# A change to a kernel

A Trainium2 kernel in raw Bass. Each change is traced through the code before it is run; then its result is given, and at the end why.

## The inputs

The reference program's inputs, by name, type and shape:

~~~text
x: float32 [2, 256, 128]
ctx_1024: float32 [2, 512, 128]
L0_attn_sink_bias: float32 []
L0_attn_Wq: float32 [128, 128]
L0_attn_bq: float32 [128]
L0_attn_Wk: float32 [32, 128]
L0_attn_bk: float32 [32]
L0_attn_Wv: float32 [32, 128]
L0_attn_bv: float32 [32]
L0_attn_Wo: float32 [128, 128]
L0_attn_bo: float32 [128]
L0_xattn_Wq: float32 [128, 128]
L0_xattn_Wk: float32 [128, 128]
L0_xattn_Wv: float32 [128, 128]
L0_xattn_Wo: float32 [128, 128]
L0_ffn_router_weight: float32 [8, 128]
L0_ffn_router_bias: float32 [8]
L0_ffn_gate_up_proj: float32 [8, 128, 512]
L0_ffn_gate_up_bias: float32 [8, 512]
L0_ffn_down_proj: float32 [8, 256, 128]
L0_ffn_down_bias: float32 [8, 128]
~~~

## The kernel

This version passes the check below. Parts that the changes do not touch are left out, as marked.

~~~python
import numpy as np
import concourse.bass as bass
from concourse import mybir
from contextlib import ExitStack
P = 128
B, S, D = 2, 256, 128
T = B * S
NT = T // P
SK = 512
NKT = SK // P
H1, KV, HD1, WIN = 8, 2, 16, 32
H2, HD2 = 16, 8
NE, FI = 8, 256
NC = FI // P
TERMS = 6
SLOTS = 8
NPARTS = 3
NPAIR = H2 // 2
QUADS = 4
UNITS = B * QUADS
STEPS = 4 * UNITS
LAG2 = 8
LAGV = 2
RING = 4
LAST = STEPS + LAG2 + LAGV + 1
NX = B * NE
AHEAD = 4
FFN_FROM = STEPS
EPS = 1e-5
ONES2 = float(np.uint32(0x3F803F80).view(np.float32))
MASKED = -1e30
STRIP = (P, P + WIN)
HB = (4, 3)
VC = 2 * HD1
Q_PARTS = (0, 0, 0, 1, 1, 2)
K_PARTS = (0, 1, 2, 0, 1, 0)
PACK1 = dict(ident=P, wq=P, wk=P, wv=P, bq=1, bk=1, sink=1, head=H1, wo=P, bv=P, bo=D)
PACK2 = dict(wq=P, wk=P, wv=P, wo=P, wr=NE, br=NE, gub=4 * NE, iota=NE)
def columns(pack):
    at, out = 0, {}
    for name, n in pack.items():
        out[name] = (at, at + n)
        at += n
    return out, at
def build(nc, x, ctxT, pack1, pack2, maskc, gu, dn, db, out):
    fp32, bf16, u32 = mybir.dt.float32, mybir.dt.bfloat16, mybir.dt.uint32
    ALU, ACT, AX = mybir.AluOpType, mybir.ActivationFunctionType, mybir.AxisListType
    c1, n1 = columns(PACK1)
    c2, n2 = columns(PACK2)
    with ExitStack() as ctx:
        def sb(name, shape, dt=fp32):
            return ctx.enter_context(nc.sbuf_tensor(name, shape, dt))
        def sem(name):
            return ctx.enter_context(nc.semaphore(name))
        xs = sb("xs", [P, NT, D])
        xbo = sb("xbo", [P, NT, D])
        w1 = sb("w1", [P, n1])
        w2 = sb("w2", [P, n2])
        msk = sb("msk", [P, 4 * P + 3 * STRIP[1] + P], bf16)
        ctx_sb = sb("ctx_sb", [P, B * SK])
        db_sb = sb("db_sb", [NE, D])
        stats = sb("stats", [P, 3, NT, 6])
        mv = sb("mv", [P, 3, NT, 2])
        veps = sb("veps", [P, 3, NT])
        mhalf = sb("mhalf", [P, NT])
        rstd = sb("rstd", [P, 3, NT])
        xn = sb("xn", [P, 3, NT, D])
        xnT = sb("xnT", [P, 3, T])
        qT = sb("qT", [P, T])
        kT = sb("kT", [P, T])
        vpad = sb("vpad", [P, NT, H1, VC])
        vspill = sb("vspill", [WIN, B, H1, VC])
        negm1 = sb("negm1", [P, NT, H1])
        rmax1 = sb("rmax1", [P, NT, H1])
# ... lines 75 to 81 left out
        x1 = sb("x1", [P, NT, D])
# ... lines 83 to 100 left out
        x2 = sb("x2", [P, NT, D])
# ... lines 102 to 126 left out
        wcol = lambda name: w1[:, c1[name][0]:c1[name][1]]
        xcol = lambda name: w2[:, c2[name][0]:c2[name][1]]
        identf = wcol("ident")
        mask_at = (msk[:, 0:4 * P], msk[:, 4 * P:4 * P + 3 * STRIP[1]])
        identb = msk[:, 4 * P + 3 * STRIP[1]:]
        ps = ctx.enter_context(nc.psum_tensor("ps", [P, 8, 512], fp32))
        psb = lambda b: ps[:, b, :]
        d_x, d_w1, d_msk, d_ctx, d_w2, d_gu, d_dn = (sem(n) for n in
                                                     ("d_x", "d_w1", "d_msk", "d_ctx", "d_w2", "d_gu", "d_dn"))
# ... lines 136 to 140 left out
        ones_ready = sem("ones_ready")
        vzeroed = sem("vzeroed")
        chain = sem("chain")
        pchain = sem("pchain")
        kmid_ready = sem("kmid_ready")
        var_ready, rstd_ready, xn_ready, xbo_ready = sem("var_ready"), sem("rstd_ready"), sem("xn_ready"), sem("xbo_ready")
        xnT_ps, xnT_ready = sem("xnT_ps"), sem("xnT_ready")
        kv2_ps = sem("kv2_ps")
        khi_ready, kres_ready, kparts_ready, vaug_ready = (sem("khi_ready"), sem("kres_ready"), sem("kparts_ready"), sem("vaug_ready"))
        qkv1_ps = sem("qkv1_ps")
        qT_ready, kT_ready, kexp_ready, vpad_ready = sem("qT_ready"), sem("kT_ready"), sem("kexp_ready"), sem("vpad_ready")
        s1_ps, negm1_ready, p1_ready, esink_ready, pn1_ready = (sem("s1_ps"), sem("negm1_ready"), sem("p1_ready"), sem("esink_ready"), sem("pn1_ready"))
        spill_ready = sem("spill_ready")
        pT1_ps, pT1a_ready, pT1b_ready = sem("pT1_ps"), sem("pT1a_ready"), sem("pT1b_ready")
        q2_ps, qhi_ready, qres_ready, qparts_ready = sem("q2_ps"), sem("qhi_ready"), sem("qres_ready"), sem("qparts_ready")
        s2_ps, m2_ready = sem("s2_ps"), sem("m2_ready")
        gu3_ready, th_ready, u3_ready, bup_ready = sem("gu3_ready"), sem("th_ready"), sem("u3_ready"), sem("bup_ready")
        nmq_ready = sem("nmq_ready")
        m7_full, m7_read = sem("m7_full"), sem("m7_read")
# ... lines 160 to 166 left out
        turned_at = lambda g: (g - LAG2 - LAGV - 4) // 4 if g >= LAG2 + LAGV + 4 and (g - LAG2 - LAGV) % 4 == 0 else None
        def uses_at(g):
            out = [("o1", 3), ("y1", 3)] if g == 3 else []
            if g % 4 == 1 and 4 <= g < STEPS + 4:
                out.append(("maxima", g // 4 - 1))
            if turned_at(g) is not None:
                out.append(("outputs", turned_at(g)))
            return out + [u for at, u in ((5, ("xn2", 1)), (6, ("q2", 1)), (27, ("o2T", 0)), (28, ("y2", 0)), (31, ("xn3", 0)),
                                          (32, ("router", 0)), (35, ("cwT", 0)), (36, ("bias", 0))) if at == g]
        chunk_at = {**{FFN_FROM + n: n for n in range(NC * AHEAD)}, **{40:8,41:9,43:10}}
        CHUNKS_IN_STEPS = len(chunk_at)
        LATE = {11: ("o2T", 1), 12: ("y2", 1), 15: ("xn3", 1), 18: ("router", 1), 22: ("cwT", 1), 24: ("bias", 1)}
        Y2_CHUNK, ROUTER_CHUNK = (n for n in sorted(LATE) if LATE[n][0] in ("y2", "router"))
        USES = [("q1", 0), ("o1", 0), ("y1", 0), ("o1", 1), ("y1", 1), ("xn2", 0), ("q2", 0), ("o1", 2), ("y1", 2)] + [u for g in range(LAST + 1) for u in uses_at(g)] + [LATE[n] for n in sorted(LATE)]
        use = {u: k for k, u in enumerate(USES)}
        heads_of_bank = lambda k: [(i, min(i + HB[k], H1)) for i in range(0, H1, HB[k])]
        s1_bank = lambda t: (0, 2, 0, 4)[t]
        s2_bank = lambda g: 2 - 2 * (g % 2)
        M7 = 7
        unit = lambda u: (u // QUADS, u % QUADS)
        @block.sync
        def _(sp):
            sp.dma_start(xs[:, :, :], x.rearrange("(t p) d -> p t d", p=P)).then_inc(d_x, 16)
            sp.dma_start(w1[:, :], pack1).then_inc(d_w1, 16)
            sp.dma_start(msk[:, :], maskc).then_inc(d_msk, 16)
            sp.dma_start(gu_sb[:, :, :], gu.rearrange("e p n -> p e n")).then_inc(d_gu, 16)
            sp.dma_start(dn_sb[:, :, :, :], dn.rearrange("e (c p) d -> p e c d", p=P)).then_inc(d_dn, 16)
            sp.dma_start(db_sb[:, :], db).then_inc(d_dn, 16)
            sp.wait_ge(khi_ready, 2)
            sp.wait_ge(kmid_ready, 1)
            sp.wait_ge(kparts_ready, 4)
            sp.wait_ge(ones_ready, 1)
            for pair in range(NPAIR):
                sp.dma_start(kst[:, pair, :], kparts[2 * pair * HD2:2 * (pair + 1) * HD2, :, :]).then_inc(d_kst[pair // 2], 16)
            def stack_queries(b, pairs):
                sp.wait_ge(qparts_ready, 2 * (b + 1))
                sp.wait_ge(m7_read, use["q2", b] + 1)
                sp.wait_ge(ones_ready, 2)
                sp.wait_ge(zeroed, 4)
                for pair in pairs:
                    for s in range(2):
                        h = 2 * pair + s
                        sp.dma_start(qst[64 * s:64 * (s + 1), pair, b, s, :],
                                     qparts[h * HD2:(h + 1) * HD2, :, b * S:(b + 1) * S]).then_inc(d_qst[b * NPAIR + pair], 16)
            def stack_maxima(u):
                b, quad = unit(u)
                sp.wait_ge(m7_read, use["maxima", u] + 1)
                for s in range(2):
                    sp.dma_start(qst[64 * s + TERMS:64 * (s + 1):SLOTS, 2 * quad:2 * quad + 2, b, s, :],
                                 nmp[2 * HD2 * s:2 * HD2 * (s + 1), u % 2, :]).then_inc(d_nm[u], 16)
            stack_queries(0, range(NPAIR))
            stack_maxima(0)
            stack_maxima(1)
            stack_queries(1, range(0, 4))
            stack_maxima(2)
            stack_queries(1, range(4, NPAIR))
            for u in range(3, UNITS):
                stack_maxima(u)
            for b in range(B):
                sp.wait_ge(acc_ready, 2 * (b + 1))
                sp.dma_start(out[b * S:(b + 1) * S, :].rearrange("(t p) d -> p t d", p=P), acc[:, 2 * b:2 * b + 2, :]).then_inc(d_out, 16)
            sp.wait_ge(d_out, 16 * B)
        def split_max(pool, u):
            b, quad = unit(u)
            m = m2[:, 2 * b:2 * b + 2, 4 * quad:4 * quad + 4].rearrange("p i (g s) -> p i s g", s=2)
            k = u % 2
            pool.wait_ge(m2_ready, 4 * (u + 1))
            if u == 0:
                pool.wait_ge(ones_ready, 3)
            if u >= 2:
                pool.wait_ge(m7_full, use["maxima", u - 2] + 1)
            nc.gpsimd.tensor_scalar(nmf[:, :, :, :], m, -1.0, None, ALU.mult).then_inc(pchain, 1)
            pool.wait_ge(pchain, 4 * u + 1)
            nc.gpsimd.tensor_copy(nmq[:, k, :, :, 0, :], nmf[:, :, :, :]).then_inc(pchain, 1)
            pool.wait_ge(pchain, 4 * u + 2)
            nc.gpsimd.tensor_tensor(nmr[:, :, :, :], nmf[:, :, :, :], nmq[:, k, :, :, 0, :], ALU.subtract).then_inc(pchain, 1)
            pool.wait_ge(pchain, 4 * u + 3)
            nc.gpsimd.tensor_copy(nmq[:, k, :, :, 1, :], nmr[:, :, :, :]).then_inc(pchain, 1)
            pool.wait_ge(pchain, 4 * u + 4)
            nc.gpsimd.tensor_tensor(nmq[:, k, :, :, 2, :], nmr[:, :, :, :], nmq[:, k, :, :, 1, :], ALU.subtract).then_inc(nmq_ready, 1)
        def gate_times_up(pool, n):
            pool.wait_ge(g1_ready, n + 1)
            pool.wait_ge(u3_ready, n + 1)
            if n >= 2:
                pool.wait_ge(act_ready, n - 1)
            nc.gpsimd.tensor_tensor(gu3[:, n % 2, :], g1[:, n % 2, :], u3[:, n % 2, :], ALU.mult).then_inc(gu3_ready, 1)
        @block.gpsimd
        def _(pool):
            nc.gpsimd.memset(mhalf[:, :], -0.5).then_inc(zeroed, 1)
            nc.gpsimd.memset(vaug[:, :, :, :], 0.0).then_inc(zeroed, 1)
            pool.wait_ge(var_ready, 1)
            pool.wait_ge(zeroed, 2)
            nc.gpsimd.tensor_tensor(rstd[:, 0, :], veps[:, 0, :], mhalf[:, :], ALU.pow).then_inc(rstd_ready, 1)
            nc.gpsimd.memset(vaug[:, :, :, HD2:HD2 + 1], 1.0).then_inc(zeroed, 1)
            nc.gpsimd.memset(kparts[:, TERMS:SLOTS, :].rearrange("p a b -> p (a b)").bitcast(fp32), ONES2).then_inc(ones_ready, 1)
            nc.gpsimd.memset(qparts[:, TERMS:SLOTS, :].rearrange("p a b -> p (a b)").bitcast(fp32), 0.0).then_inc(ones_ready, 1)
            nc.gpsimd.memset(nmq[:, :, :, :, :, :].rearrange("p a b c d e -> p (a b c d e)").bitcast(fp32), 0.0).then_inc(ones_ready, 1)
            nc.gpsimd.memset(qst[:, :, :, :, :].rearrange("p a b c d -> p (a b c d)").bitcast(fp32), 0.0).then_inc(zeroed, 1)
            pool.wait_ge(d_x, 16)
            pool.wait_ge(d_w1, 16)
            nc.gpsimd.tensor_tensor(xbo[:, :, :], xs[:, :, :], wcol("bo").unsqueeze(1).to_broadcast([P, NT, D]), ALU.add).then_inc(xbo_ready, 1)
            pool.wait_ge(kres_ready, 1)
            nc.gpsimd.tensor_copy(kparts[:, 1, :], kres[:, :]).then_inc(kmid_ready, 1)
            nc.gpsimd.tensor_copy(kparts[:, 4, :], kres[:, :]).then_inc(kparts_ready, 1)
            pool.wait_ge(kmid_ready, 1)
            nc.gpsimd.tensor_tensor(kparts[:, 2, :], kres[:, :], kparts[:, 1, :], ALU.subtract).then_inc(kparts_ready, 1)
            pool.wait_ge(d_w2, 16)
            nc.gpsimd.tensor_scalar(bup[:, :], xcol("gub"), 1.0, None, ALU.add).then_inc(bup_ready, 1)
            for k, (n, b) in enumerate(((1, 0), (1, 1), (2, 0), (2, 1))):
                if k == 1:
                    split_max(pool, 0)
                if k == 2:
                    for u in range(1, UNITS - 1):
                        split_max(pool, u)
                if k == 3:
                    split_max(pool, UNITS - 1)
                    for chunk in range(Y2_CHUNK):
                        gate_times_up(pool, chunk)
                pool.wait_ge(var_ready, 2 + k)
                nc.gpsimd.tensor_tensor(rstd[:, n, 2 * b:2 * b + 2], veps[:, n, 2 * b:2 * b + 2], mhalf[:, 0:2], ALU.pow).then_inc(rstd_ready, 1)
            for n in range(Y2_CHUNK, NX * NC):
                gate_times_up(pool, n)
        @block.scalar
        def _(act):
            act.dma_start(ctx_sb[:, :], ctxT).then_inc(d_ctx, 16)
            act.dma_start(w2[:, :], pack2).then_inc(d_w2, 16)
            act.wait_ge(xnT_ps, 1)
            nc.scalar.activation(xnT[:, 0, :], psb(6), ACT.Copy).then_inc(xnT_ready, 1)
            act.wait_ge(qkv1_ps, 1)
            nc.scalar.activation(kT[:, :], psb(0), ACT.Identity, bias=wcol("bk")).then_inc(kT_ready, 1)
            def context_keys():
                act.wait_ge(kv2_ps, 1)
                for c in range(2):
                    nc.scalar.activation(kparts[:, 0, c * 512:(c + 1) * 512], psb(5 + c), ACT.Copy).then_inc(khi_ready, 1)
            def context_values():
                act.wait_ge(khi_ready, 2)
                for j, term in enumerate((3, 5)):
                    nc.scalar.activation(kparts[:, term, :], kparts[:, 0, :], ACT.Copy).then_inc(kparts_ready, 1)
                act.wait_ge(kv2_ps, 2)
                act.wait_ge(zeroed, 3)
                for c in range(2):
                    nc.scalar.activation(vaug[:, 4 * c:4 * c + 4, :, 0:HD2],
                                         psb(5 + c).rearrange("p (t h d) -> p t h d", t=4, d=HD2), ACT.Copy).then_inc(vaug_ready, 1)
            def softmax1(t):
                k = t % 2
                act.wait_ge(negm1_ready, t + 1)
                for i, (h0, h1) in enumerate(heads_of_bank(k)):
                    for h in range(h0, h1):
                        src = ps[:, s1_bank(t) + i, (h - h0) * STRIP[k]:(h - h0 + 1) * STRIP[k]]
                        if t >= 2 and h == 0:
                            act.wait_ge(pn1_ready, t - 1)
                        nc.scalar.activation(p1[:, k, h, 0:STRIP[k]], src, ACT.Exp, bias=negm1[:, t, h:h + 1],
                                             accum_out=sums1[:, t, h:h + 1]).then_inc(p1_ready, 1)
                nc.scalar.activation(esink[:, t, :], negm1[:, t, :], ACT.Exp, bias=wcol("sink")).then_inc(esink_ready, 1)
            def pT1_half(t):
                act.wait_ge(pT1_ps, t + 1)
                if t >= 2:
                    act.wait_ge(m7_full, use["o1", t - 2] + 1)
                nc.scalar.activation(pT1[:, t % 2, 0:4, :], psb(s1_bank(t)).rearrange("p (h q) -> p h q", h=4), ACT.Copy).then_inc(pT1a_ready, 1)
            def turn1(t):
                act.wait_ge(m7_full, use["o1", t] + 1)
                nc.scalar.activation(oT1[:, t % 2, :], ps[:, M7, 0:P], ACT.Copy).then_inc(m7_read, 1)
            def single(kind, b):
                k = use[kind, b]
                cols = slice(b * S, (b + 1) * S)
                if kind in ("xn2", "o2T", "xn3"):
                    dst = {"xn2": xnT[:, 1, cols], "o2T": o2T[:, cols], "xn3": xnT[:, 2, cols]}[kind]
                    act.wait_ge(m7_full, k + 1)
                    nc.scalar.activation(dst, ps[:, M7, 0:S], ACT.Copy).then_inc(m7_read, 1)
                if kind == "q2":
                    act.wait_ge(m7_full, k + 1)
                    nc.scalar.activation(qparts[:, 0:3, cols], ps[:, M7, 0:S].unsqueeze(1).to_broadcast([P, 3, S]), ACT.Copy).then_inc(qhi_ready, 1)
                if kind == "router":
                    act.wait_ge(lg_ready, b + 1)
                    nc.scalar.activation(ex[:, 2 * b:2 * b + 2, :], lg[:, 2 * b:2 * b + 2, :], ACT.Exp).then_inc(ex_ready, 1)
            softmax1(0)
# ... lines 343 to 355 left out
            def exponentials(g):
                if g >= RING:
                    act.wait_ge(pv_step, g - RING + 1)
                for pair in range(2):
                    n = 2 * g + pair
                    act.wait_ge(st_ps, n + 1)
                    nc.scalar.activation(pT2[:, g % RING, 2 * pair:2 * pair + 2, :],
                                         psb(4 + n % 2).rearrange("p (s q) -> p s q", s=2), ACT.Exp,
                                         scale=float(HD2) ** -0.5).then_inc(p2_ready, 1)
            def out_quad(u):
                act.wait_ge(pv_step, 4 * u + 4)
                if u >= 2:
                    act.wait_ge(m7_full, use["outputs", u - 2] + 1)
                nc.scalar.activation(oq[:, u % 2, :], ps[:, 6, 0:S], ACT.Copy).then_inc(oq_ready, 1)
            def max_rows(u):
                act.wait_ge(m7_full, use["maxima", u] + 1)
                if u >= 2:
                    act.wait_ge(d_nm[u - 2], 16 * 2)
                nc.scalar.activation(nmp[:, u % 2, :], ps[0:4 * HD2, M7, 0:S], ACT.Copy).then_inc(m7_read, 1)
            def expert_half(n):
                bias_u = bup[:, 4 * (n // NC % NE) + NC + n % NC:4 * (n // NC % NE) + NC + n % NC + 1]
                act.wait_ge(u_ps, n + 1)
                if n == 0:
                    act.wait_ge(bup_ready, 1)
                if n >= 2:
                    act.wait_ge(u3_ready, n - 1)
                nc.scalar.activation(u1[:, n % 2, :], ps[:, 2 + n % 2, 0:S], ACT.Identity, bias=bias_u).then_inc(u1_ready, 1)
                act.wait_ge(g1_ready, n + 1)
                if n >= 2:
                    act.wait_ge(act_ready, n - 1)
                nc.scalar.activation(th[:, n % 2, :], g1[:, n % 2, :], ACT.Tanh, scale=0.5 * 1.702).then_inc(th_ready, 1)
            for g in range(LAST + 1):
# ... lines 388 to 408 left out
        def _(dve):
            links = [0]
            def link(ins):
                links[0] += 1
                ins.then_inc(chain, 1)
                dve.wait_ge(chain, links[0])
            def moments(n, src, tiles):
                for t in tiles:
                    links[0] += 1
                    nc.vector.bn_stats(stats[:, n, t, :], src[:, t, :]).then_inc(chain, 1)
                dve.wait_ge(chain, links[0])
                for t in tiles:
                    last = nc.vector.bn_aggr(mv[:, n, t, :], stats[:, n, t, :])
                link(last)
                tt = slice(tiles[0], tiles[-1] + 1)
                nc.vector.tensor_scalar(veps[:, n, tt], mv[:, n, tt, 1], EPS, None, ALU.add).then_inc(var_ready, 1)
            def normalise(n, src, tiles, k):
                dve.wait_ge(rstd_ready, k)
                for t in tiles:
                    nc.vector.tensor_scalar(xn[:, n, t, :], src[:, t, :], mv[:, n, t, 0:1], rstd[:, n, t:t + 1],
                                            ALU.subtract, ALU.mult).then_inc(xn_ready, 1)
            tiles_of = lambda b: range(2 * b, 2 * b + 2)
            nc.vector.memset(vpad[:, :, :, :], 0.0).then_inc(vzeroed, 1)
            nc.vector.memset(vspill[:, :, :, :], 0.0).then_inc(vzeroed, 1)
            dve.wait_ge(d_x, 16)
            moments(0, xs, range(NT))
            normalise(0, xs, range(NT), 1)
            dve.wait_ge(d_w1, 16)
            dve.wait_ge(m7_full, use["q1", 0] + 1)
            nc.vector.tensor_scalar(qT[:, :], psb(M7), wcol("bq"), float(HD1) ** -0.5, ALU.add, ALU.mult).then_inc(m7_read, 1)
            dve.wait_ge(kT_ready, 1)
            def spread_keys(b):
                cols = slice(b * S, (b + 1) * S)
                for h in range(H1):
                    nc.vector.tensor_scalar(kexp[:, h, cols], kT[:, cols], w1[:, c1["head"][0] + h:c1["head"][0] + h + 1], None, ALU.mult).then_inc(kexp_ready, 1)
            by_pair = lambda v: v.rearrange("p h c -> p (h c)").rearrange("p (g k d) -> p g k d", k=4, d=HD1)[:, :, 0:4:3, :]
            rows = lambda v: v.rearrange("p (g r d) -> p g r d", r=2, d=HD1)
            spread_keys(0)
            dve.wait_ge(qkv1_ps, 2)
            dve.wait_ge(vzeroed, 2)
            for b in range(B):
                nc.vector.tensor_tensor(by_pair(vspill[:, b, :, :]), rows(ps[0:WIN, 2, b * P:(b + 1) * P]), rows(wcol("bv")[0:WIN]), ALU.add).then_inc(vpad_ready, 1)
            for t in range(NT):
                nc.vector.tensor_tensor(by_pair(vpad[:, t, :, :]), rows(ps[:, 5, t * P:(t + 1) * P]), rows(wcol("bv")), ALU.add).then_inc(vpad_ready, 1)
            def context_keys():
                dve.wait_ge(khi_ready, 2)
                link(nc.vector.tensor_tensor(kres[:, 0:512], psb(5), kparts[:, 0, 0:512], ALU.subtract))
                nc.vector.tensor_tensor(kres[:, 512:1024], psb(6), kparts[:, 0, 512:1024], ALU.subtract).then_inc(kres_ready, 1)
            def maxima1(t):
                k = t % 2
                dve.wait_ge(s1_ps, t + 1)
                if k == 0:
                    link(nc.vector.tensor_reduce(rmax1[:, t, :], ps[:, s1_bank(t):s1_bank(t) + 2, :].rearrange("p b (h j) -> p (b h) j", h=4), AX.X, ALU.max))
                else:
                    a = s1_bank(t)
                    nc.vector.tensor_reduce(rmax1[:, t, 0:6].rearrange("p (b h) -> p b h", b=2),
                                            ps[:, a:a + 2, 0:3 * STRIP[1]].rearrange("p b (h j) -> p b h j", h=3), AX.X, ALU.max)
                    link(nc.vector.tensor_reduce(rmax1[:, t, 6:8], ps[:, a + 2, 0:2 * STRIP[1]].rearrange("p (h j) -> p h j", h=2), AX.X, ALU.max))
                nc.vector.tensor_scalar(negm1[:, t, :], rmax1[:, t, :], wcol("sink"), -1.0, ALU.max, ALU.mult).then_inc(negm1_ready, 1)
            def normalise_p(t):
                k = t % 2
                dve.wait_ge(p1_ready, H1 * (t + 1))
                dve.wait_ge(esink_ready, t + 1)
                link(nc.vector.tensor_tensor(den1[:, t, :], sums1[:, t, :], esink[:, t, :], ALU.add))
                link(nc.vector.reciprocal(rden1[:, t, :], den1[:, t, :]))
                if t >= 2:
                    dve.wait_ge(pT1_ps, t - 1)
                nc.vector.tensor_tensor(pn1[:, k, :, 0:STRIP[k]], p1[:, k, :, 0:STRIP[k]],
                                        rden1[:, t, :].unsqueeze(2).to_broadcast([P, H1, STRIP[k]]), ALU.mult).then_inc(pn1_ready, 1)
                if k == 1:
                    dve.wait_ge(pn1_ready, t + 1)
                    if t == 3:
                        dve.wait_ge(m7_full, use["o1", 1] + 1)
                    nc.vector.transpose(pTs[:, :, :], pn1[0:WIN, 1, :, 0:WIN]).then_inc(spill_ready, 1)
            def pT1_half(t):
                dve.wait_ge(pT1_ps, t + 1)
                if t >= 2:
                    dve.wait_ge(m7_full, use["o1", t - 2] + 1)
                nc.vector.tensor_copy(pT1[:, t % 2, 4:8, :], psb(s1_bank(t) + 1).rearrange("p (h q) -> p h q", h=4)).then_inc(pT1b_ready, 1)
            def residual1(t):
                dve.wait_ge(m7_full, use["y1", t] + 1)
                dve.wait_ge(xbo_ready, 1)
                nc.vector.tensor_tensor(x1[:, t, :], ps[:, M7, P:2 * P], xbo[:, t, :], ALU.add).then_inc(m7_read, 1)
            def single(kind, b):
                k = use[kind, b]
                cols = slice(b * S, (b + 1) * S)
                tt = slice(2 * b, 2 * b + 2)
                if kind == "q2":
                    dve.wait_ge(qhi_ready, b + 1)
                    link(nc.vector.tensor_tensor(qres[:, cols], ps[:, M7, 0:S], qparts[:, 0, cols], ALU.subtract))
                    nc.vector.tensor_copy(qparts[:, 3, cols], qres[:, cols]).then_inc(qparts_ready, 1)
                    nc.vector.tensor_copy(qparts[:, 4, cols], qres[:, cols]).then_inc(qparts_ready, 1)
                    dve.wait_ge(qparts_ready, 2 * b + 1)
                    nc.vector.tensor_tensor(qparts[:, 5, cols], qres[:, cols], qparts[:, 3, cols], ALU.subtract).then_inc(m7_read, 1)
                if kind == "y2":
                    dve.wait_ge(m7_full, k + 1)
                    nc.vector.tensor_tensor(x2[:, tt, :], ps[:, M7, 0:S].rearrange("p (t d) -> p t d", t=2), x1[:, tt, :], ALU.add).then_inc(m7_read, 1)
                    dve.wait_ge(m7_read, k + 1)
                    moments(2, x2, tiles_of(b))
                if kind == "router":
                    dve.wait_ge(m7_full, k + 1)
                    br = xcol("br").unsqueeze(1).to_broadcast([P, 2, NE])
                    nc.vector.tensor_tensor(lg[:, tt, :], ps[:, M7, 0:2 * NE].rearrange("p (t e) -> p t e", e=NE), br, ALU.add).then_inc(m7_read, 1)
                    dve.wait_ge(m7_read, k + 1)
                    link(nc.vector.tensor_reduce(lmax[:, tt], lg[:, tt, :], AX.X, ALU.max))
                    nc.vector.tensor_tensor(lg[:, tt, :], lg[:, tt, :], lmax[:, tt].unsqueeze(2).to_broadcast([P, 2, NE]), ALU.subtract).then_inc(lg_ready, 1)
                if kind == "cwT":
                    dve.wait_ge(m7_full, k + 1)
                    nc.vector.tensor_copy(cwT[:, cols], ps[0:NE, M7, 0:S]).then_inc(m7_read, 1)
                if kind == "bias":
                    dve.wait_ge(m7_full, k + 1)
                    nc.vector.tensor_tensor(acc[:, tt, :], ps[:, M7, 0:S].rearrange("p (t d) -> p t d", t=2), x2[:, tt, :], ALU.add).then_inc(m7_read, 1)
            def top_two(b):
                tt = slice(2 * b, 2 * b + 2)
                dve.wait_ge(ex_ready, b + 1)
                link(nc.vector.tensor_reduce(esum[:, tt], ex[:, tt, :], AX.X, ALU.add))
                link(nc.vector.reciprocal(rsum[:, tt], esum[:, tt]))
                link(nc.vector.tensor_tensor(sc[:, tt, :], ex[:, tt, :], rsum[:, tt].unsqueeze(2).to_broadcast([P, 2, NE]), ALU.mult))
                for t in tiles_of(b):
                    last = nc.vector.max(top[:, t, :], sc[:, t, :])
                link(last)
                for t in tiles_of(b):
                    last = nc.vector.max_index(topi[:, t, :], top[:, t, :], sc[:, t, :])
                link(last)
                link(nc.vector.tensor_copy(topf[:, tt, :], topi[:, tt, :]))
                iota = xcol("iota").unsqueeze(1).to_broadcast([P, 2, NE])
                for k in range(2):
                    last = nc.vector.tensor_tensor(hit[:, k, tt, :], iota, topf[:, tt, k:k + 1].to_broadcast([P, 2, NE]), ALU.is_equal)
                link(last)
                for k in range(2):
                    last = nc.vector.tensor_tensor(hw[:, k, tt, :], hit[:, k, tt, :], top[:, tt, k:k + 1].to_broadcast([P, 2, NE]), ALU.mult)
                link(last)
                nc.vector.tensor_tensor(cw[:, tt, :], hw[:, 0, tt, :], hw[:, 1, tt, :], ALU.add).then_inc(cw_ready, 1)
                dve.wait_ge(cw_ready, b + 1)
                link(nc.vector.tensor_scalar(cwh[:, tt, :], cw[:, tt, :], 0.5, None, ALU.mult))
            maxima1(0)
            spread_keys(1)
            maxima1(1)
            context_keys()
            normalise_p(0)
            pT1_half(0)
            normalise_p(1)
            residual1(0)
            pT1_half(1)
            residual1(1)
            dve.wait_ge(m7_read, use["y1", 1] + 1)
            moments(1, x1, tiles_of(0))
            normalise(1, x1, tiles_of(0), 2)
            maxima1(2)
            single("q2", 0)
            def head_outputs(u):
                b, quad = unit(u)
                dve.wait_ge(m7_full, use["outputs", u] + 1)
                o = ps[:, M7, 0:S].rearrange("p (i k c) -> p i k c", i=2, c=32)
                link(nc.vector.reciprocal(rs2[:, 2 * b:2 * b + 2, 4 * quad:4 * quad + 4], o[:, :, :, HD2]))
                nc.vector.tensor_tensor(o2[:, 2 * b:2 * b + 2, 32 * quad:32 * quad + 32].rearrange("p i (k d) -> p i k d", d=HD2),
                                        o[:, :, :, 0:HD2],
                                        rs2[:, 2 * b:2 * b + 2, 4 * quad:4 * quad + 4].unsqueeze(3).to_broadcast([P, 2, 4, HD2]),
                                        ALU.mult).then_inc(m7_read, 1)
            def expert_half(n):
                bias_g = w2[:, c2["gub"][0] + 4 * (n // NC % NE) + n % NC:c2["gub"][0] + 4 * (n // NC % NE) + n % NC + 1]
                dve.wait_ge(g_ps, n + 1)
                nc.vector.tensor_scalar(g1[:, n % 2, :], ps[:, n % 2, 0:S], bias_g, 7.0, ALU.add, ALU.min).then_inc(g1_ready, 1)
                dve.wait_ge(u1_ready, n + 1)
                nc.vector.tensor_scalar(u3[:, n % 2, :], u1[:, n % 2, :], -6.0, 8.0, ALU.max, ALU.min).then_inc(u3_ready, 1)
                if n >= 1:
                    activate(n - 1)
            def expert_chunk(n):
                expert_half(n)
                if n % NC == NC - 1 and n // NC >= AHEAD:
                    combine(n // NC - AHEAD)
            def activate(n):
                m, c = n // NC, n % NC
                dve.wait_ge(gu3_ready, n + 1)
                dve.wait_ge(th_ready, n + 1)
                if m >= AHEAD and c == 0:
                    dve.wait_ge(dn_ps, m - AHEAD + 1)
                nc.vector.scalar_tensor_tensor(act_sb[:, m % AHEAD, c, :], th[:, n % 2, :], 1.0, gu3[:, n % 2, :], ALU.add, ALU.mult).then_inc(act_ready, 1)
            def combine(m):
                b, e = m // NE, m % NE
                dve.wait_ge(dn_ps, m + 1)
                if e == 0:
                    dve.wait_ge(m7_read, use["bias", b] + 1)
                else:
                    dve.wait_ge(dn_used, 2 * (m - b))
                for t in tiles_of(b):
                    nc.vector.scalar_tensor_tensor(acc[:, t, :], ps[:, 4 + m % 2, (t % 2) * D:(t % 2 + 1) * D], cwh[:, t, e:e + 1], acc[:, t, :],
                                                   ALU.mult, ALU.add).then_inc(acc_ready if e == NE - 1 else dn_used, 1)
            def row_maxima(g):
                b, quad = unit(g // 4)
                qt, pair = 2 * b + g % 4 // 2, 2 * quad + g % 2
                dve.wait_ge(s2_ps, g + 1)
                nc.vector.tensor_reduce(m2[:, qt, 2 * pair:2 * pair + 2], ps[:, s2_bank(g):s2_bank(g) + 2, :], AX.X, ALU.max).then_inc(m2_ready, 1)
# ... lines 602 to 607 left out
            for g in range(LAST + 1):
                if g < STEPS:
                    if g >= 1:
                        row_maxima(g)
                if g == 2:
                    pT1_half(3)
                if g == 3:
                    residual1(3)
                    dve.wait_ge(m7_read, use["y1", 3] + 1)
                    moments(1, x1, tiles_of(1))
                if g == 4:
                    normalise(1, x1, tiles_of(1), 3)
                for kind, k in uses_at(g):
                    if kind == "outputs":
                        head_outputs(k)
                    elif kind not in ("o1", "y1", "maxima"):
                        single(kind, k)
                if g == 29:
                    normalise(2, x2, tiles_of(0), 4)
                if g == 33:
                    top_two(0)
                if g in chunk_at:
                    expert_chunk(chunk_at[g])
            for n in range(CHUNKS_IN_STEPS, NX * NC):
                if n in LATE:
                    single(*LATE[n])
                expert_chunk(n)
                if n == Y2_CHUNK:
                    normalise(2, x2, tiles_of(1), 5)
                if n == ROUTER_CHUNK:
                    top_two(1)
            activate(NX * NC - 1)
            for m in range(NX - AHEAD, NX):
                combine(m)
        @block.tensor
        def _(pe):
            mm = nc.tensor.matmul
            pe.wait_ge(d_w1, 16)
            for t in range(NT):
                pe.wait_ge(xn_ready, t + 1)
                last = nc.tensor.transpose(ps[:, 6, t * P:(t + 1) * P], xn[:, 0, t, :], identf)
            last.then_inc(xnT_ps, 1)
            pe.wait_ge(xnT_ready, 1)
            mm(psb(M7), wcol("wq"), xnT[:, 0, :], start=True, stop=True).then_inc(m7_full, 1)
            mm(psb(0), wcol("wk"), xnT[:, 0, :], start=True, stop=True).then_inc(qkv1_ps, 1)
            for t in range(NT):
                mm(ps[:, 5, t * P:(t + 1) * P], xnT[:, 0, t * P:(t + 1) * P], wcol("wv"), start=True, stop=True)
            for b in range(B):
                k0 = b * S + P - WIN
                last = mm(ps[0:WIN, 2, b * P:(b + 1) * P], xnT[:, 0, k0:k0 + WIN], wcol("wv"), start=True, stop=True)
            last.then_inc(qkv1_ps, 1)
            def context_keys():
                pe.wait_ge(d_ctx, 16)
                pe.wait_ge(d_w2, 16)
                pe.wait_ge(vpad_ready, B + NT)
                for c in range(2):
                    last = mm(psb(5 + c), xcol("wk"), ctx_sb[:, c * 512:(c + 1) * 512], start=True, stop=True)
                last.then_inc(kv2_ps, 1)
            def context_values():
                pe.wait_ge(kres_ready, 1)
                for k in range(B * NKT):
                    last = mm(ps[:, 5 + k // 4, (k % 4) * P:(k % 4 + 1) * P], ctx_sb[:, k * P:(k + 1) * P], xcol("wv"), start=True, stop=True)
                last.then_inc(kv2_ps, 1)
            def strip_scores(t):
                k, a = t % 2, s1_bank(t)
                key0 = (t // 2) * S + (P - WIN if k else 0)
                if t == 2:
                    pe.wait_ge(pT1a_ready, 1)
                    pe.wait_ge(pT1b_ready, 1)
                if t == 3:
                    pe.wait_ge(p1_ready, 2 * H1)
                    pe.wait_ge(vaug_ready, 2)
                for i, (h0, h1) in enumerate(heads_of_bank(k)):
                    n = (h1 - h0) * STRIP[k]
                    mm(ps[:, a + i, 0:n], identb, mask_at[k][:, 0:n], start=True, stop=False)
                    last = mm(ps[:, a + i, 0:n].rearrange("p (h j) -> p h j", h=h1 - h0), qT[:, t * P:(t + 1) * P],
                              kexp[:, h0:h1, key0:key0 + STRIP[k]], start=False, stop=True)
                last.then_inc(s1_ps, 1)
            def strip_transposes(t):
                k, a = t % 2, s1_bank(t)
                pe.wait_ge(pn1_ready, t + 1)
                for h in range(H1):
                    last = nc.tensor.transpose(ps[:, a + h // 4, (h % 4) * P:(h % 4 + 1) * P], pn1[:, k, h, STRIP[k] - P:STRIP[k]], identf)
                last.then_inc(pT1_ps, 1)
            def strip_output(t):
                k = t % 2
                pe.wait_ge(pT1a_ready, t + 1)
                pe.wait_ge(pT1b_ready, t + 1)
                pe.wait_ge(m7_read, use["o1", t])
                if k == 1:
                    pe.wait_ge(spill_ready, t // 2 + 1)
                for odd in range(2):
                    for r in range(0, P, VC):
                        h = 2 * (r // VC) + odd
                        last = mm(ps[r:r + VC, M7, 0:P], vpad[:, t, h, :], pT1[:, k, h, :], start=not odd, stop=bool(odd) and k == 0)
                if k == 1:
                    for odd in range(2):
                        for r in range(0, P, VC):
                            h = 2 * (r // VC) + odd
                            last = mm(ps[r:r + VC, M7, 0:WIN], vspill[:, t // 2, h, :], pTs[:, h, :], start=False, stop=bool(odd))
                last.then_inc(m7_full, 1)
                pe.wait_ge(m7_read, use["y1", t])
                mm(ps[:, M7, P:2 * P], oT1[:, k, :], wcol("wo"), start=True, stop=True).then_inc(m7_full, 1)
            def single(kind, b):
                k = use[kind, b]
                pe.wait_ge(m7_read, k)
                two = range(2)
                at = lambda j: ps[:, M7, j * P:(j + 1) * P]
                if kind == "xn2":
                    pe.wait_ge(xn_ready, NT + 2 * b + 2)
                    last = [nc.tensor.transpose(at(j), xn[:, 1, 2 * b + j, :], identf) for j in two][-1]
                if kind == "q2":
                    last = mm(ps[:, M7, 0:S], xcol("wq"), xnT[:, 1, b * S:(b + 1) * S], start=True, stop=True)
                if kind == "maxima":
                    pe.wait_ge(nmq_ready, b + 1)
                    last = [mm(ps[0:4 * HD2, M7, j * P:(j + 1) * P], nmq[:, b % 2, j, :, :, :].rearrange("p s j g -> p (s j g)"), identb,
                               start=True, stop=True) for j in two][-1]
                if kind == "outputs":
                    pe.wait_ge(oq_ready, b + 1)
                    last = [nc.tensor.transpose(at(j), oq[:, b % 2, j * P:(j + 1) * P], identf) for j in two][-1]
                if kind == "o2T":
                    last = [nc.tensor.transpose(at(j), o2[:, 2 * b + j, :], identf) for j in two][-1]
                if kind == "y2":
                    last = [mm(at(j), o2T[:, (2 * b + j) * P:(2 * b + j + 1) * P], xcol("wo"), start=True, stop=True) for j in two][-1]
                if kind == "xn3":
                    pe.wait_ge(xn_ready, 2 * NT + 2 * b + 2)
                    last = [nc.tensor.transpose(at(j), xn[:, 2, 2 * b + j, :], identf) for j in two][-1]
                if kind == "router":
                    last = [mm(ps[:, M7, j * NE:(j + 1) * NE], xnT[:, 2, (2 * b + j) * P:(2 * b + j + 1) * P], xcol("wr"), start=True, stop=True) for j in two][-1]
                if kind == "cwT":
                    pe.wait_ge(cw_ready, b + 1)
                    last = [nc.tensor.transpose(ps[0:NE, M7, j * P:(j + 1) * P], cw[:, 2 * b + j, :], identf) for j in two][-1]
                if kind == "bias":
                    pe.wait_ge(d_dn, 32)
                    last = [mm(at(j), cwT[:, (2 * b + j) * P:(2 * b + j + 1) * P], db_sb[:, :], start=True, stop=True) for j in two][-1]
                last.then_inc(m7_full, 1)
            pe.wait_ge(d_msk, 16)
            pe.wait_ge(m7_read, use["q1", 0] + 1)
            pe.wait_ge(kexp_ready, H1)
            strip_scores(0)
            pe.wait_ge(vpad_ready, B)
            strip_scores(1)
            context_keys()
            strip_transposes(0)
            strip_output(0)
            context_values()
            strip_transposes(1)
            strip_output(1)
            pe.wait_ge(kexp_ready, B * H1)
            strip_scores(2)
            single("xn2", 0)
            single("q2", 0)
            strip_scores(3)
            def row_scores(g):
                b, quad = unit(g // 4)
# ... lines 763 to 775 left out
            def key_scores(g):
                b, quad = unit(g // 4)
                k0 = b * SK + g % 4 * P
                for pair in range(2):
# ... lines 780 to 785 left out
                    mm(psb(4 + n % 2), kst[:, 2 * quad + pair, k0:k0 + P], qst[:, 2 * quad + pair, b, :, :],
                       start=True, stop=True).then_inc(st_ps, 1)
            def weighted_values(g):
                b, quad = unit(g // 4)
                step = g % 4
                if step == 0:
                    if g >= 4:
                        pe.wait_ge(oq_ready, g // 4)
                pe.wait_ge(p2_ready, 2 * g + 2)
                for k in range(4):
                    last = mm(ps[32 * k:32 * k + 32, 6, 0:S], vaug[:, b * NKT + step, 4 * quad + k, :], pT2[:, g % RING, k, :],
                              start=(step == 0), stop=(step == NKT - 1))
                last.then_inc(pv_step, 1)
            def up(n):
                m, c = n // NC, n % NC
                b, e = m // NE, m % NE
                if n % (NC * NE) == 0:
                    pe.wait_ge(m7_read, use["xn3", b] + 1)
                if n >= 2:
                    pe.wait_ge(g1_ready, n - 1)
                else:
                    pe.wait_ge(m2_ready, STEPS)
                mm(ps[:, n % 2, 0:S], gu_sb[:, e, c * P:(c + 1) * P], xnT[:, 2, b * S:(b + 1) * S], start=True, stop=True).then_inc(g_ps, 1)
                if n >= 2:
                    pe.wait_ge(u1_ready, n - 1)
# ... lines 811 to 827 left out
            def chunk(n):
                if n % NC == 0 and n // NC >= AHEAD:
                    down(n // NC - AHEAD)
                up(n)
# ... lines 832 to 863 left out
def kernel(**inputs):
# ... lines 865 to 869 left out
    rows = lambda v: np.broadcast_to(v.reshape(1, -1), (P, v.size))
# ... lines 871 to 883 left out
    masks = [np.tile(np.where(ok, 0.0, MASKED), (1, n)) for ok, n in ((first, HB[0]), (second, HB[1]))]
# ... lines 885 to 891 left out
    args = [nc.dram_tensor(k, v.shape, mybir.dt.from_np(v.dtype), kind="ExternalInput").ap() for k, v in arrays.items()]
    out = nc.dram_tensor("out", (T, D), mybir.dt.float32, kind="ExternalOutput").ap()
# ... lines 894 to 897 left out
~~~

## The check

Each version is built for the chip and then run in the instruction-level simulator with its race detector on. The run must end, and the outputs must be finite and agree with the reference within bounds. A version can fail by a data race, a semaphore race, a deadlock, NaN or inf, wrong values, a read of memory that it has not written, or a refusal by the build. The simulator fills memory that was never written with NaN and refuses most reads of bytes that still belong to an earlier tile.

## Change 1, to the kernel above

~~~diff
--- before.py
+++ after.py
@@ -62,7 +62,7 @@
         stats = sb("stats", [P, 3, NT, 6])
         mv = sb("mv", [P, 3, NT, 2])
         veps = sb("veps", [P, 3, NT])
-        mhalf = sb("mhalf", [P, NT])
+        mhalf = sb("mhalf", [P, 2])
         rstd = sb("rstd", [P, 3, NT])
         xn = sb("xn", [P, 3, NT, D])
         xnT = sb("xnT", [P, 3, T])
@@ -147,7 +147,7 @@
         xnT_ps, xnT_ready = sem("xnT_ps"), sem("xnT_ready")
         kv2_ps = sem("kv2_ps")
         khi_ready, kres_ready, kparts_ready, vaug_ready = (sem("khi_ready"), sem("kres_ready"), sem("kparts_ready"), sem("vaug_ready"))
-        qkv1_ps = sem("qkv1_ps")
+        kv1_ps = sem("kv1_ps")
         qT_ready, kT_ready, kexp_ready, vpad_ready = sem("qT_ready"), sem("kT_ready"), sem("kexp_ready"), sem("vpad_ready")
         s1_ps, negm1_ready, p1_ready, esink_ready, pn1_ready = (sem("s1_ps"), sem("negm1_ready"), sem("p1_ready"), sem("esink_ready"), sem("pn1_ready"))
         spill_ready = sem("spill_ready")
@@ -177,7 +177,7 @@
         CHUNKS_IN_STEPS = len(chunk_at)
         LATE = {11: ("o2T", 1), 12: ("y2", 1), 15: ("xn3", 1), 18: ("router", 1), 22: ("cwT", 1), 24: ("bias", 1)}
         Y2_CHUNK, ROUTER_CHUNK = (n for n in sorted(LATE) if LATE[n][0] in ("y2", "router"))
-        USES = [("q1", 0), ("o1", 0), ("y1", 0), ("o1", 1), ("y1", 1), ("xn2", 0), ("q2", 0), ("o1", 2), ("y1", 2)] + [u for g in range(LAST + 1) for u in uses_at(g)] + [LATE[n] for n in sorted(LATE)]
+        USES = [("q1", 0), ("o1", 0), ("y1", 0), ("q1", 1), ("v1", 1), ("o1", 1), ("y1", 1), ("xn2", 0), ("q2", 0), ("o1", 2), ("y1", 2)] + [u for g in range(LAST + 1) for u in uses_at(g)] + [LATE[n] for n in sorted(LATE)]
         use = {u: k for k, u in enumerate(USES)}
         heads_of_bank = lambda k: [(i, min(i + HB[k], H1)) for i in range(0, H1, HB[k])]
         s1_bank = lambda t: (0, 2, 0, 4)[t]
@@ -254,9 +254,10 @@
         def _(pool):
             nc.gpsimd.memset(mhalf[:, :], -0.5).then_inc(zeroed, 1)
             nc.gpsimd.memset(vaug[:, :, :, :], 0.0).then_inc(zeroed, 1)
-            pool.wait_ge(var_ready, 1)
             pool.wait_ge(zeroed, 2)
-            nc.gpsimd.tensor_tensor(rstd[:, 0, :], veps[:, 0, :], mhalf[:, :], ALU.pow).then_inc(rstd_ready, 1)
+            for b in range(B):
+                pool.wait_ge(var_ready, b + 1)
+                nc.gpsimd.tensor_tensor(rstd[:, 0, 2 * b:2 * b + 2], veps[:, 0, 2 * b:2 * b + 2], mhalf[:, 0:2], ALU.pow).then_inc(rstd_ready, 1)
             nc.gpsimd.memset(vaug[:, :, :, HD2:HD2 + 1], 1.0).then_inc(zeroed, 1)
             nc.gpsimd.memset(kparts[:, TERMS:SLOTS, :].rearrange("p a b -> p (a b)").bitcast(fp32), ONES2).then_inc(ones_ready, 1)
             nc.gpsimd.memset(qparts[:, TERMS:SLOTS, :].rearrange("p a b -> p (a b)").bitcast(fp32), 0.0).then_inc(ones_ready, 1)
@@ -282,7 +283,7 @@
                     split_max(pool, UNITS - 1)
                     for chunk in range(Y2_CHUNK):
                         gate_times_up(pool, chunk)
-                pool.wait_ge(var_ready, 2 + k)
+                pool.wait_ge(var_ready, B + 1 + k)
                 nc.gpsimd.tensor_tensor(rstd[:, n, 2 * b:2 * b + 2], veps[:, n, 2 * b:2 * b + 2], mhalf[:, 0:2], ALU.pow).then_inc(rstd_ready, 1)
             for n in range(Y2_CHUNK, NX * NC):
                 gate_times_up(pool, n)
@@ -290,10 +291,12 @@
         def _(act):
             act.dma_start(ctx_sb[:, :], ctxT).then_inc(d_ctx, 16)
             act.dma_start(w2[:, :], pack2).then_inc(d_w2, 16)
-            act.wait_ge(xnT_ps, 1)
-            nc.scalar.activation(xnT[:, 0, :], psb(6), ACT.Copy).then_inc(xnT_ready, 1)
-            act.wait_ge(qkv1_ps, 1)
-            nc.scalar.activation(kT[:, :], psb(0), ACT.Identity, bias=wcol("bk")).then_inc(kT_ready, 1)
+            for b in range(B):
+                act.wait_ge(xnT_ps, b + 1)
+                nc.scalar.activation(xnT[:, 0, b * S:(b + 1) * S], ps[:, 6, b * S:(b + 1) * S], ACT.Copy).then_inc(xnT_ready, 1)
+            for b in range(B):
+                act.wait_ge(kv1_ps, 2 * b + 1)
+                nc.scalar.activation(kT[:, b * S:(b + 1) * S], ps[:, 4, b * S:(b + 1) * S], ACT.Identity, bias=wcol("bk")).then_inc(kT_ready, 1)
             def context_keys():
                 act.wait_ge(kv2_ps, 1)
                 for c in range(2):
@@ -431,25 +434,32 @@
             nc.vector.memset(vpad[:, :, :, :], 0.0).then_inc(vzeroed, 1)
             nc.vector.memset(vspill[:, :, :, :], 0.0).then_inc(vzeroed, 1)
             dve.wait_ge(d_x, 16)
-            moments(0, xs, range(NT))
-            normalise(0, xs, range(NT), 1)
-            dve.wait_ge(d_w1, 16)
-            dve.wait_ge(m7_full, use["q1", 0] + 1)
-            nc.vector.tensor_scalar(qT[:, :], psb(M7), wcol("bq"), float(HD1) ** -0.5, ALU.add, ALU.mult).then_inc(m7_read, 1)
-            dve.wait_ge(kT_ready, 1)
+            for b in range(B):
+                moments(0, xs, tiles_of(b))
+            for b in range(B):
+                normalise(0, xs, tiles_of(b), b + 1)
+            def queries1(b):
+                cols = slice(b * S, (b + 1) * S)
+                dve.wait_ge(m7_full, use["q1", b] + 1)
+                nc.vector.tensor_scalar(qT[:, cols], ps[:, M7, 0:S], wcol("bq"), float(HD1) ** -0.5, ALU.add, ALU.mult).then_inc(m7_read, 1)
             def spread_keys(b):
                 cols = slice(b * S, (b + 1) * S)
+                dve.wait_ge(kT_ready, b + 1)
                 for h in range(H1):
                     nc.vector.tensor_scalar(kexp[:, h, cols], kT[:, cols], w1[:, c1["head"][0] + h:c1["head"][0] + h + 1], None, ALU.mult).then_inc(kexp_ready, 1)
             by_pair = lambda v: v.rearrange("p h c -> p (h c)").rearrange("p (g k d) -> p g k d", k=4, d=HD1)[:, :, 0:4:3, :]
             rows = lambda v: v.rearrange("p (g r d) -> p g r d", r=2, d=HD1)
+            def spread_values(b, bank):
+                nc.vector.tensor_tensor(by_pair(vspill[:, b, :, :]), rows(ps[0:WIN, bank, 2 * P:3 * P]), rows(wcol("bv")[0:WIN]), ALU.add).then_inc(vpad_ready, 1)
+                for j in range(2):
+                    last = nc.vector.tensor_tensor(by_pair(vpad[:, 2 * b + j, :, :]), rows(ps[:, bank, j * P:(j + 1) * P]), rows(wcol("bv")), ALU.add)
+                    last.then_inc(vpad_ready if j == 0 or bank != M7 else m7_read, 1)
+            dve.wait_ge(d_w1, 16)
+            queries1(0)
             spread_keys(0)
-            dve.wait_ge(qkv1_ps, 2)
+            dve.wait_ge(kv1_ps, 2)
             dve.wait_ge(vzeroed, 2)
-            for b in range(B):
-                nc.vector.tensor_tensor(by_pair(vspill[:, b, :, :]), rows(ps[0:WIN, 2, b * P:(b + 1) * P]), rows(wcol("bv")[0:WIN]), ALU.add).then_inc(vpad_ready, 1)
-            for t in range(NT):
-                nc.vector.tensor_tensor(by_pair(vpad[:, t, :, :]), rows(ps[:, 5, t * P:(t + 1) * P]), rows(wcol("bv")), ALU.add).then_inc(vpad_ready, 1)
+            spread_values(0, 5)
             def context_keys():
                 dve.wait_ge(khi_ready, 2)
                 link(nc.vector.tensor_tensor(kres[:, 0:512], psb(5), kparts[:, 0, 0:512], ALU.subtract))
@@ -549,11 +559,14 @@
             pT1_half(0)
             normalise_p(1)
             residual1(0)
+            queries1(1)
+            dve.wait_ge(m7_full, use["v1", 1] + 1)
+            spread_values(1, M7)
             pT1_half(1)
             residual1(1)
             dve.wait_ge(m7_read, use["y1", 1] + 1)
             moments(1, x1, tiles_of(0))
-            normalise(1, x1, tiles_of(0), 2)
+            normalise(1, x1, tiles_of(0), 3)
             maxima1(2)
             single("q2", 0)
             def head_outputs(u):
@@ -616,14 +629,14 @@
                     dve.wait_ge(m7_read, use["y1", 3] + 1)
                     moments(1, x1, tiles_of(1))
                 if g == 4:
-                    normalise(1, x1, tiles_of(1), 3)
+                    normalise(1, x1, tiles_of(1), 4)
                 for kind, k in uses_at(g):
                     if kind == "outputs":
                         head_outputs(k)
                     elif kind not in ("o1", "y1", "maxima"):
                         single(kind, k)
                 if g == 29:
-                    normalise(2, x2, tiles_of(0), 4)
+                    normalise(2, x2, tiles_of(0), 5)
                 if g == 33:
                     top_two(0)
                 if g in chunk_at:
@@ -633,7 +646,7 @@
                     single(*LATE[n])
                 expert_chunk(n)
                 if n == Y2_CHUNK:
-                    normalise(2, x2, tiles_of(1), 5)
+                    normalise(2, x2, tiles_of(1), 6)
                 if n == ROUTER_CHUNK:
                     top_two(1)
             activate(NX * NC - 1)
@@ -642,24 +655,33 @@
         @block.tensor
         def _(pe):
             mm = nc.tensor.matmul
+            cols = lambda b: slice(b * S, (b + 1) * S)
+            def queries1(b):
+                pe.wait_ge(m7_read, use["q1", b])
+                mm(ps[:, M7, 0:S], wcol("wq"), xnT[:, 0, cols(b)], start=True, stop=True).then_inc(m7_full, 1)
+            def keys1(b):
+                pe.wait_ge(xnT_ready, b + 1)
+                mm(ps[:, 4, cols(b)], wcol("wk"), xnT[:, 0, cols(b)], start=True, stop=True).then_inc(kv1_ps, 1)
+            def values1(b, bank):
+                for j in range(2):
+                    t = 2 * b + j
+                    mm(ps[:, bank, j * P:(j + 1) * P], xnT[:, 0, t * P:(t + 1) * P], wcol("wv"), start=True, stop=True)
+                k0 = b * S + P - WIN
+                return mm(ps[0:WIN, bank, 2 * P:3 * P], xnT[:, 0, k0:k0 + WIN], wcol("wv"), start=True, stop=True)
             pe.wait_ge(d_w1, 16)
-            for t in range(NT):
-                pe.wait_ge(xn_ready, t + 1)
-                last = nc.tensor.transpose(ps[:, 6, t * P:(t + 1) * P], xn[:, 0, t, :], identf)
-            last.then_inc(xnT_ps, 1)
-            pe.wait_ge(xnT_ready, 1)
-            mm(psb(M7), wcol("wq"), xnT[:, 0, :], start=True, stop=True).then_inc(m7_full, 1)
-            mm(psb(0), wcol("wk"), xnT[:, 0, :], start=True, stop=True).then_inc(qkv1_ps, 1)
-            for t in range(NT):
-                mm(ps[:, 5, t * P:(t + 1) * P], xnT[:, 0, t * P:(t + 1) * P], wcol("wv"), start=True, stop=True)
             for b in range(B):
-                k0 = b * S + P - WIN
-                last = mm(ps[0:WIN, 2, b * P:(b + 1) * P], xnT[:, 0, k0:k0 + WIN], wcol("wv"), start=True, stop=True)
-            last.then_inc(qkv1_ps, 1)
+                for t in range(2 * b, 2 * b + 2):
+                    pe.wait_ge(xn_ready, t + 1)
+                    last = nc.tensor.transpose(ps[:, 6, t * P:(t + 1) * P], xn[:, 0, t, :], identf)
+                last.then_inc(xnT_ps, 1)
+            keys1(0)
+            queries1(0)
+            values1(0, 5).then_inc(kv1_ps, 1)
+            keys1(1)
             def context_keys():
                 pe.wait_ge(d_ctx, 16)
                 pe.wait_ge(d_w2, 16)
-                pe.wait_ge(vpad_ready, B + NT)
+                pe.wait_ge(vpad_ready, 3)
                 for c in range(2):
                     last = mm(psb(5 + c), xcol("wk"), ctx_sb[:, c * 512:(c + 1) * 512], start=True, stop=True)
                 last.then_inc(kv2_ps, 1)
@@ -745,11 +767,14 @@
             pe.wait_ge(m7_read, use["q1", 0] + 1)
             pe.wait_ge(kexp_ready, H1)
             strip_scores(0)
-            pe.wait_ge(vpad_ready, B)
+            pe.wait_ge(kT_ready, B)
             strip_scores(1)
             context_keys()
             strip_transposes(0)
             strip_output(0)
+            queries1(1)
+            pe.wait_ge(m7_read, use["v1", 1])
+            values1(1, M7).then_inc(m7_full, 1)
             context_values()
             strip_transposes(1)
             strip_output(1)
~~~

### Trace

1. Hunks in order.
- `mhalf` shrinks to `[P, 2]`.
- `qkv1_ps` is renamed `kv1_ps`.
- USES gains `("q1", 1), ("v1", 1)` after `("y1", 0)`.
- GpSimd: `rstd[:, 0]` is made in two halves; later `var_ready` waits become `B + 1 + k`.
- ACT: the `xnT` copy from bank 6 and the `kT` activation are split by batch; `kT` now comes from bank 4.
- DVE prologue: moments and normalise by batch; new `queries1`, `spread_values`; `kT_ready` wait inside `spread_keys`.
- DVE: `queries1(1)` and `spread_values(1, M7)` after `residual1(0)`; normalise counts go up by one.
- PE: transposes by batch into bank 6, keys in bank 4, values of batch 0 in bank 5, of batch 1 in bank 7; waits `vpad_ready, 3` and `kT_ready, B`.

2. `mhalf`. Both GpSimd readers use `mhalf[:, 0:2]`, and the memset writes `[P, 2]`, ordered by `pool.wait_ge(zeroed, 2)`, which needs both memsets. No reader of four columns remains in print.

3. `var_ready` and `rstd_ready`. `moments(0, ...)` increments `var_ready` to 1, then 2. GpSimd waits 1, 2, then `B + 1 + k` = 3, 4, 5, 6 for (1,0), (1,1), (2,0), (2,1). `rstd_ready` reaches 2 in the prologue and 3 to 6 after it; DVE waits 1, 2, then 3, 4, 5, 6. The counts agree in order.

4. Does the renumbering of bank 7 close? New indices: q1,0=0; o1,0=1; y1,0=2; q1,1=3; v1,1=4; o1,1=5; y1,1=6; xn2,0=7.
- PE `queries1(0)` gives `m7_full` 1; DVE reads, `m7_read` 1.
- `strip_output(0)` waits 1, gives full 2; ACT `turn1(0)` gives read 2. The y1 matmul waits 2, gives full 3; `residual1(0)` gives read 3.
- `queries1(1)` waits 3, full 4; DVE waits 4, read 4.
- `values1(1, M7)` waits 4, full 5. `spread_values(1, M7)` increments `vpad_ready` twice, and its last read gives `m7_read` 5.
- `strip_output(1)` waits 5. Every use has one full and one read.

5. `values1(1, M7)` has three `start=True` matmuls in one bank. Each is a complete product on disjoint columns. As the Trainium skill says on its PSUM page, such a start clears written-bits and leaves the data, so nothing is lost. Columns end at 384 of 512.

6. `vpad_ready`. `spread_values(0, 5)` gives 3 (vspill, j=0, j=1). PE `context_keys` waits 3 before overwriting bank 5. The batch-1 pads are read in `strip_output(2)`, after `m7_read` 9, hence after the later DVE write in the same FIFO. The old `vpad_ready, B` wait guarded bank 2, which the prologue no longer writes.

7. `kv1_ps`. PE order: keys1(0) → 1, values1(0) → 2, keys1(1) → 3. ACT waits `2 * b + 1` = 1 and 3; DVE waits 2. `strip_scores(1)` writes banks 2, 3 and 4; `kT_ready, B` orders it behind both ACT reads of bank 4. `context_keys` overwrites bank 6 after `xnT_ready` 2 was awaited in `keys1(1)`. `strip_scores(2)` reads `qT` columns 256 to 383; PE has awaited `m7_read` 4, so they are written.

8. Deadlock around the new bank 7 uses? PE `context_values` now follows DVE `queries1(1)`, which follows `normalise_p(1)`, which needs `softmax1(1)` on ACT. The ACT call order is in lines 343 to 355, left out; no printed line shows `softmax1(1)` behind ACT `context_values`. The rest runs forward: DVE `context_keys` precedes, so `kres_ready` is met. No cycle is visible.

9. Bank 6 in the split prologue. PE runs, for b = 0:
`last = nc.tensor.transpose(ps[:, 6, t * P:(t + 1) * P], xn[:, 0, t, :], identf)` for t = 0, 1, then `last.then_inc(xnT_ps, 1)`. ACT waits `xnT_ps` 1 and reads `ps[:, 6, 0:256]` on all 128 partitions. What must PE await before t = 2? Only `pe.wait_ge(xn_ready, 3)`, set by DVE `normalise`. Neither that nor `rstd_ready` depends on the ACT read. So PE writes bank 6, columns 256 to 511, while ACT may still read columns 0 to 255 of bank 6. The bytes are disjoint, but bank and quadrants are the same. In the old code one copy followed all four transposes.

10. Is this harmless because columns differ? The Trainium skill's PSUM page says no: TensorE writing and ScalarE reading one bank and quadrant raise a collision error, disjoint columns included, and the reader mostly gets wrong data; the guard must be by bank, not by address. Timing does not separate them either: DVE normalises tiles 2 and 3 directly after 0 and 1 once the second `rstd` half exists, and an ACT read of 256 columns takes around 400 ns by the skill's formula, so the windows are likely to meet.

11. Bank 4 has the same shape. After `keys1(0)` gives `kv1_ps` 1, ACT reads `ps[:, 4, 0:256]`. `keys1(1)` writes `ps[:, 4, 256:512]` after only `pe.wait_ge(xnT_ready, b + 1)` = 2, which ACT signals before it starts the `kT` read. Nothing orders PE's write with ACT's first `kT` read. PE has `queries1(0)` and `values1(0, 5)` in between, yet those carry no wait on ACT's read.

12. Bank 5: values of batch 0 only, read by DVE after `kv1_ps` 2, rewritten after `vpad_ready` 3. Bank 7 is strictly serialised by step 4. Operands: each DVE tensor op takes one PSUM input and one SBUF input, from partition 0, which is legal.

13. Weighing. The counters, indices and data reads close. What remains is an unordered pair in bank 6 (PE transposes 2 and 3 against ACT's first `xnT` copy), met first, and a second in bank 4 (`keys1(1)` against ACT's first `kT` read). Both are missing on every schedule, as no semaphore links them. The bytes do not overlap, so a detector that looked only at bytes would let it through; the check counts a bank conflict as a race. The forecast is a data race by PSUM bank conflict at bank 6, with some doubt about the detector's granularity.

Verdict before the run: it fails with a data race (chance of passing: 33 in 100).

### Result

The version failed with a data race.

~~~text
PsumBankConflict: PSUM bank conflict (core 0): Activation READ(ps) and the earlier PE WRITE(ps) both use PSUM bank 6, partitions 0-31, and nothing orders them: the earlier instruction is PE instruction #4 and engine Activation is only synchronized with PE instructions through #2.
Prior Instruction I-1553 :  PE Matmult wait:S[xn_ready]>=4 out=[dt.float32@ps_set+3456:[[4096, 128], [1, 128]]] in=[dt.float32@w1_set:[[907, 128], [1, 128]], dt.float32@xn_set+384:[[1536, 128], [1, 128]]] start_tensor_calc=True stop_tensor_calc=True is_transpose=True tile_size=(128, 128) tile_position=(0, 0)  update:S[xnT_ps]++1
Current Instruction I-393 : ACT Activation wait:S[xnT_ps]>=1 out=[dt.float32@xnT_set:[[1536, 128], [1, 256]]] in=[dt.float32@ps_set+3072:[[4096, 128], [1, 256]], 0, 1, 0] func=ActivationFunctionType.Copy  update:S[xnT_ready]++1
~~~

## Trying a fix

Step 9 found this: `ps_set+3456` is bank 6, column 384, the fourth transpose (PE #4); Activation's read at `ps_set+3072` awaits only `xnT_ps` 1 (PE #2). Step 11 has the same slip. A separate bank per batch cures both without delaying PE.

~~~diff
--- before.py
+++ after.py
@@ -294,8 +294,8 @@
             for b in range(B):
                 act.wait_ge(xnT_ps, b + 1)
-                nc.scalar.activation(xnT[:, 0, b * S:(b + 1) * S], ps[:, 6, b * S:(b + 1) * S], ACT.Copy).then_inc(xnT_ready, 1)
+                nc.scalar.activation(xnT[:, 0, b * S:(b + 1) * S], ps[:, 6 - 3 * b, b * S:(b + 1) * S], ACT.Copy).then_inc(xnT_ready, 1)
             for b in range(B):
                 act.wait_ge(kv1_ps, 2 * b + 1)
-                nc.scalar.activation(kT[:, b * S:(b + 1) * S], ps[:, 4, b * S:(b + 1) * S], ACT.Identity, bias=wcol("bk")).then_inc(kT_ready, 1)
+                nc.scalar.activation(kT[:, b * S:(b + 1) * S], ps[:, 4 - 2 * b, b * S:(b + 1) * S], ACT.Identity, bias=wcol("bk")).then_inc(kT_ready, 1)
             def context_keys():
                 act.wait_ge(kv2_ps, 1)
@@ -662,5 +662,5 @@
             def keys1(b):
                 pe.wait_ge(xnT_ready, b + 1)
-                mm(ps[:, 4, cols(b)], wcol("wk"), xnT[:, 0, cols(b)], start=True, stop=True).then_inc(kv1_ps, 1)
+                mm(ps[:, 4 - 2 * b, cols(b)], wcol("wk"), xnT[:, 0, cols(b)], start=True, stop=True).then_inc(kv1_ps, 1)
             def values1(b, bank):
                 for j in range(2):
@@ -673,5 +673,5 @@
                 for t in range(2 * b, 2 * b + 2):
                     pe.wait_ge(xn_ready, t + 1)
-                    last = nc.tensor.transpose(ps[:, 6, t * P:(t + 1) * P], xn[:, 0, t, :], identf)
+                    last = nc.tensor.transpose(ps[:, 6 - 3 * b, t * P:(t + 1) * P], xn[:, 0, t, :], identf)
                 last.then_inc(xnT_ps, 1)
             keys1(0)
~~~

Transposes use banks 6 and 3, keys banks 4 and 2, so no PE write meets ACT's read of the other batch. `strip_scores(1)` rewrites banks 2, 3 and 4 only after `kT_ready` 2, when all those reads are done. No count changes. What remains is the left-out ACT order, which could still deadlock if `context_values` precedes `softmax1(1)`, or a later bank conflict that the first one hid. A pass is likely. Chance of passing: 82 in 100.

The patched version passed the check.

The run confirms that the four lines together pass in the simulator; the patched version was not run on a chip. The patch cures the fault. It adds no wait and keeps the split by batch, at the price of banks 3 and 2 in the prologue. The two lines that move the keys were not tested alone. The pass also answers, in the simulator, the forecast's worry over the left-out ACT order.

## Why change 1 failed

The deciding rule is on the Trainium skill's PSUM page: two engines must be kept apart by bank and quadrant, not by address. In the kernel before the change, `xnT_ps` was posted once, after all four transposes, and one copy of `psb(6)` followed. The keys were likewise one matmul and one read. A run on a chip would be harmed if the two accesses overlap in time: that page measured an error, and wrong data for readers, even at disjoint columns.

The trace in hindsight. The forecast was right. Steps 9 and 10 decided it: they found that PE's wait for t = 2 and 3 has no link to ACT's first `xnT` copy, and judged the pair by bank and not by byte. The message settles the doubt in step 13 about "the detector's granularity": it reports bank and partitions although the bytes differ. Step 8 rested on left-out lines for the ACT call order; the patched version keeps that code and ends, which closes it in the simulator. The second pair, in step 11, was not reached in the failing run. The patched version does not have it, as `keys1(1)` writes bank 2 while ACT's first `kT` read is in bank 4.

To carry over. When a change splits one PSUM producer and one reader on another engine into halves, check that the second half's write either is ordered with the first half's read, before or after it, or goes to a different bank or quadrant. Disjoint columns of one bank and quadrant are not enough.
